# First-FFN result gather for batch 1: accumulate-DMA straight into the residual tiles in place of the row ring and the Vector add

A Trainium2 kernel in raw Bass, reviewed for correctness before it was run.

## The reference

~~~python
import numpy as np
import jax
import jax.numpy as jnp
def _softmax(x, axis=-1):
    return jax.nn.softmax(x, axis=axis)
def _gelu(x):
    return jax.nn.gelu(x, approximate=True)
def _silu(x):
    return jax.nn.silu(x)
def _sigmoid(x):
    return jax.nn.sigmoid(x)
def _layernorm(x, axis=-1, eps=1e-05):
    m = jnp.mean(x, axis=axis, keepdims=True)
    v = jnp.var(x, axis=axis, keepdims=True)
    return (x - m) / jnp.sqrt(v + eps)
def _scatter_add(tgt, idx, src, axis=0):
    return tgt.at[idx].add(src)
def _segment_sum(src, seg, n):
    return jax.ops.segment_sum(src, seg, n)
kernel_name = 'mk_macaron_d1_jaxref_r4_98a085'
def setup_inputs(seed: int=0):
    np.random.seed(seed)
    _w = jnp.asarray
    def _L0_attn_setup():
        import jax, jax.numpy as jnp
        import numpy as np
        B, T = (4, 512)
        D_MODEL = 256
        N_HEADS = 8
        HEAD_DIM = 64
        KV_LRANK = 64
        def _orthogonalize_per_head(w):
            chunks = w.reshape(N_HEADS, HEAD_DIM, D_MODEL)
            def ns(m):
                A = m @ m.T
                Bm = 1.5 * jnp.eye(HEAD_DIM, dtype=m.dtype) - 0.5 * A
                return Bm @ m
            return jax.vmap(ns)(chunks).reshape(w.shape)
        key = jax.random.key(seed)
        ks = jax.random.split(key, 6)
        def lin(k, out_dim, in_dim):
            bound = 1.0 / np.sqrt(in_dim)
            return jax.random.uniform(k, (out_dim, in_dim), jnp.float32, -bound, bound)
        Wq = _orthogonalize_per_head(lin(ks[0], N_HEADS * HEAD_DIM, D_MODEL))
        return {'x': jax.random.normal(ks[1], (B, T, D_MODEL), jnp.float32), 'Wq': Wq, 'Wkv_down': lin(ks[2], KV_LRANK, D_MODEL), 'Wk_up': lin(ks[3], N_HEADS * HEAD_DIM, KV_LRANK), 'Wv_up': lin(ks[4], N_HEADS * HEAD_DIM, KV_LRANK), 'Wo': lin(ks[5], D_MODEL, N_HEADS * HEAD_DIM)}
    _L0_attn_in = _L0_attn_setup()
    def _L0_ffn_setup():
        import jax, jax.numpy as jnp
        import numpy as np
        B, S, H, I, E = (2, 1024, 256, 128, 8)
        key = jax.random.key(seed)
        ks = jax.random.split(key, 5)
        scale_h = 1.0 / np.sqrt(H)
        scale_i = 1.0 / np.sqrt(I)
        return {'hidden_states': jax.random.normal(ks[0], (B, S, H), dtype=jnp.float32), 'gate_w': jax.random.normal(ks[1], (E, H), dtype=jnp.float32) * scale_h, 'w_gate': jax.random.normal(ks[2], (E, I, H), dtype=jnp.float32) * scale_h, 'w_up': jax.random.normal(ks[3], (E, I, H), dtype=jnp.float32) * scale_h, 'w_down': jax.random.normal(ks[4], (E, H, I), dtype=jnp.float32) * scale_i}
    _L0_ffn_in = _L0_ffn_setup()
    _d = {'L0_attn_x': _L0_attn_in['x'], 'L0_attn_Wq': _L0_attn_in['Wq'], 'L0_attn_Wkv_down': _L0_attn_in['Wkv_down'], 'L0_attn_Wk_up': _L0_attn_in['Wk_up'], 'L0_attn_Wv_up': _L0_attn_in['Wv_up'], 'L0_attn_Wo': _L0_attn_in['Wo'], 'L0_ffn_gate_w': _L0_ffn_in['gate_w'], 'L0_ffn_w_gate': _L0_ffn_in['w_gate'], 'L0_ffn_w_up': _L0_ffn_in['w_up'], 'L0_ffn_w_down': _L0_ffn_in['w_down']}
    _x0 = _d['L0_attn_x']
    _d['L0_attn_x'] = jax.random.normal(jax.random.fold_in(jax.random.key(seed), 1), (4, 1024, 256), dtype=_x0.dtype)
    del _x0
    return _d
def reference(L0_attn_x, L0_attn_Wq, L0_attn_Wkv_down, L0_attn_Wk_up, L0_attn_Wv_up, L0_attn_Wo, L0_ffn_gate_w, L0_ffn_w_gate, L0_ffn_w_up, L0_ffn_w_down):
    def _L0_attn_ref(x, Wq, Wkv_down, Wk_up, Wv_up, Wo):
        import jax, jax.numpy as jnp
        import numpy as np
        B, T = (4, 512)
        D_MODEL = 256
        N_HEADS = 8
        HEAD_DIM = 64
        KV_LRANK = 64
        def _orthogonalize_per_head(w):
            chunks = w.reshape(N_HEADS, HEAD_DIM, D_MODEL)
            def ns(m):
                A = m @ m.T
                Bm = 1.5 * jnp.eye(HEAD_DIM, dtype=m.dtype) - 0.5 * A
                return Bm @ m
            return jax.vmap(ns)(chunks).reshape(w.shape)
        b, t, _ = x.shape
        q = (x @ Wq.T).reshape(b, t, N_HEADS, HEAD_DIM)
        kv_latent = x @ Wkv_down.T
        k = (kv_latent @ Wk_up.T).reshape(b, t, N_HEADS, HEAD_DIM)
        v = (kv_latent @ Wv_up.T).reshape(b, t, N_HEADS, HEAD_DIM)
        scale = HEAD_DIM ** (-0.5)
        scores = jnp.einsum('bqhd,bkhd->bhqk', q, k) * scale
        attn = jax.nn.softmax(scores, axis=-1)
        out = jnp.einsum('bhqk,bkhd->bqhd', attn, v)
        out = out.reshape(b, t, N_HEADS * HEAD_DIM)
        return out @ Wo.T
    def _L0_ffn_ref(hidden_states, gate_w, w_gate, w_up, w_down):
        import jax, jax.numpy as jnp
        import numpy as np
        B, S, H, I, E = (2, 1024, 256, 128, 8)
        b, s, h = hidden_states.shape
        x = hidden_states.reshape(-1, h)
        logits = x @ gate_w.T
        top_v = jnp.max(logits, axis=-1)
        sel = jnp.argmax(logits, axis=-1)
        rw = jax.nn.sigmoid(top_v)
        out = jnp.zeros_like(x)
        n_exp = gate_w.shape[0]
        for e in range(n_exp):
            mask = (sel == e).astype(x.dtype)
            xs = x * (rw * mask)[:, None]
            g = xs @ w_gate[e].T
            u = xs @ w_up[e].T
            out = out + u * jax.nn.silu(g) @ w_down[e].T
        return out.reshape(b, s, h)
    x = L0_attn_x
    x = x + 0.5 * _L0_ffn_ref(_layernorm(x, axis=-1), L0_ffn_gate_w, L0_ffn_w_gate, L0_ffn_w_up, L0_ffn_w_down)
    x = x + _L0_attn_ref(_layernorm(x, axis=-1), L0_attn_Wq, L0_attn_Wkv_down, L0_attn_Wk_up, L0_attn_Wv_up, L0_attn_Wo)
    x = x + 0.5 * _L0_ffn_ref(_layernorm(x, axis=-1), L0_ffn_gate_w, L0_ffn_w_gate, L0_ffn_w_up, L0_ffn_w_down)
    return x
_drawn_inputs = setup_inputs
def setup_inputs(seed=0):
    import zlib
    import numpy as np
    out = dict(_drawn_inputs(seed))
    spreads = {}
    factors = {'L0_attn_Wq': 3.989,
     'L0_attn_Wkv_down': 4.05,
     'L0_attn_Wk_up': 3.821,
     'L0_attn_Wv_up': 3.5,
     'L0_attn_Wo': 3.448}
    for name, (base, spread) in spreads.items():
        noise = np.random.default_rng([zlib.crc32(name.encode()), seed]).standard_normal(out[name].shape)
        drawn = base * np.exp(spread * noise) if base else spread * noise
        out[name] = jnp.asarray(drawn.astype(out[name].dtype))
    for name, factor in factors.items():
        out[name] = (out[name] * factor).astype(out[name].dtype)
    return out
~~~

## The kernel before

This version passed the check below.

Parts that the change does not touch are left out, as marked.

~~~python
from contextlib import ExitStack
import concourse.bass as bass
from concourse import mybir
from concourse.alu_op_type import AluOpType as ALU
ACT = mybir.ActivationFunctionType
F32 = mybir.dt.float32
BF16 = mybir.dt.bfloat16
F32R = mybir.dt.float32r
I32 = mybir.dt.int32
AX_X = mybir.AxisListType.X
ds = bass.ds
P = 128
D = 256
DC = D // P
BATCH = 4
SEQ = 1024
TOK = BATCH * SEQ
NT = TOK // P
HEADS = 8
HD = 64
PAIRS = HEADS // 2
EXPERTS = 8
INNER = 128
SLOT_TILES = NT + EXPERTS
SLOTS = SLOT_TILES * P
EPS = 1e-5
SCALE = HD ** -0.5
HALF = 512
QT = SEQ // P
KT = SEQ // P
STEPS = 2 * KT
BLOCKS = STEPS // 2
MAXES = QT * 2
LOADS = 4
LAG = 3
GROUP = 4
GROUPS = NT // GROUP
QUAD = 32
STORE = 4
STRIDE = 2
FIRST = STRIDE * P
RING = 4
ROW_PAIRS = QT // 2
QUERY_BLOCKS = (3, 4)
LAST_PAIRS = ((0, 7), (1, 0), (1, 7), (2, 0))
BACK_BLOCK = (2, 3)
ROUTE_PAIR = PAIRS - 1
XS = D + 4
SCALE_AT, SHIFT_AT, ID_AT = D, D + 1, D + 2
AHEAD = BATCH // 2 * QT
AHEAD_TILES = AHEAD + EXPERTS - 1
LATE_TILES = NT - AHEAD + EXPERTS - 1
SLOT_TILES_2 = AHEAD_TILES + LATE_TILES
NOWHERE = 1 << 20
RING_2 = AHEAD
LOADING = 8
FIRST_LATE = 6
JOINED = NT // 2
MAX_PIECES = MAXES // BLOCKS
BACK = QT + ROW_PAIRS + 2
TILES = {"f1": SLOT_TILES, "f2": SLOT_TILES_2}
DONE = {"f1": 0, "f2": SLOT_TILES}
TURN = {"a": 1, "b": 2}
FOLD_O = (7, 4)
QUARTERS = HALF // P
PROBS = 4
def build(nc, x_in, gate_t, w_gu, w_dn, w_q, w_k, w_v, w_o_t, w_kvd, out):
    with ExitStack() as ctx:
        def sb(name, shape, dt=F32):
            return ctx.enter_context(nc.sbuf_tensor(name, shape, dt))
        sems = {}
        def sem(name):
            if name not in sems:
                sems[name] = ctx.enter_context(nc.semaphore(name))
            return sems[name]
        scaled_x = nc.dram_tensor("scaled_x", [TOK, D], F32, kind="Internal").ap()
        sorted_y = nc.dram_tensor("sorted_y", [SLOTS, D], F32, kind="Internal").ap()
        sorted_x = nc.dram_tensor("sorted_x", [SLOT_TILES_2 * P, XS], F32, kind="Internal").ap()
# ... lines 79 to 103 left out
        st = sb("st", [P, 8, NT])
        slots = sb("slots", [P, NT], I32)
        slot_row = sb("slot_row", [P, NT], I32)
        token_of = sb("token_of", [P, SLOT_TILES], I32)
# ... lines 108 to 130 left out
        def route_tmp(n):
            return arena_a[:, 6144 + n * 256:6144 + (n + 1) * 256].rearrange("p (t e) -> p t e", e=EXPERTS)
        att_o = arena_b[:, 0:4096].rearrange("p (h n) -> p h n", h=PAIRS)
        probs = [half[:, i * SEQ:(i + 1) * SEQ].rearrange("p (a n) -> p a n", a=2)
                 for half in (arena_b[:, 4096:6144], hot_store) for i in range(2)]
        def kept(k, kt):
            return k * (KT - 1) + kt - 1
        def prob(k, kt):
            return probs[kept(k, kt) % PROBS]
        prob_sum = arena_b[:, 6144:8192].rearrange("p (b a n) -> p b a n", b=2, a=2)
        take_at = [0]
        def take(n, w):
            a = take_at[0]
            take_at[0] += n * w
            return arena_b[:, a:a + n * w].rearrange("p (b n) -> p b n", b=n)
        q_raw, k_raw, v_raw, o_raw = take(PAIRS, D), take(PAIRS, HD), take(PAIRS, HD), take(PAIRS, D)
        rows_back = take(RING, D)
        rows_in = take(RING, D)
        x_col = rows_store[:, 0:2, :]
# ... lines 150 to 163 left out
        EXPERT_ROWS = {"f1": (rows_in, rows_t, silu_g, hid, hid_t), "f2": (scaled_2, rows_t_2, silu_g_2, hid_2, hid_t_2)}
# ... lines 165 to 170 left out
        ps = [ctx.enter_context(nc.psum_tensor(f"ps{i}", [P, 2, HALF], F32)) for i in range(3)]
        ps_o = ctx.enter_context(nc.psum_tensor("ps_o", [P, HALF], F32))
        ps_x = ctx.enter_context(nc.psum_tensor("ps_x", [P, HALF], F32))
# ... lines 174 to 178 left out
        out_tiles = out.rearrange("b (t p) d -> p (b t) d", p=P)
        def x_tile(t):
            return x_res[:, ds(t * XS, D)] if not isinstance(t, int) else x_res[:, t * XS:t * XS + D]
        x_all = x_res[:, :].rearrange("p (t n) -> p t n", n=XS)
        def each(eng, n, body):
# ... lines 184 to 187 left out
        def pe_router(pe):
# ... lines 189 to 192 left out
            def turn(q):
                if q >= 2:
                    pe.wait_ge(sem("x_copied"), DC * (q - 1))
                for c in range(DC):
                    for j in range(GROUP):
                        x = x_tile(GROUP * q + j)[:, c * P:(c + 1) * P]
                        last = nc.tensor.transpose(banks[2 * (q % 2) + c][:, j * P:(j + 1) * P], x, ident[:, :])
                    last.then_inc(sem("x_turned"), 1)
# ... lines 201 to 241 left out
        def dve_router(dve):
# ... lines 243 to 248 left out
            for g in range(LOADS):
                dve.wait_ge(sem(f"x_loaded{g}"), 16)
                for t in range(g * NT // LOADS, (g + 1) * NT // LOADS):
                    tile_stats(t, "f1")
            dve_stats(dve, "f1", 0, NT)
        link_count = [0]
        def link(ins):
            link_count[0] += 1
            ins.then_inc(sem("dve_link"), 1)
            nc.vector.wait_ge(sem("dve_link"), link_count[0])
        def tile_stats(t, tag):
            nc.vector.bn_stats(stats[:, ds(t, 1), :], x_tile(t)).then_inc(sem(f"stats_{tag}"), 1)
        def dve_stats(dve, tag, t0, t1, part=0):
            dve_variance(dve, tag, t0, t1)
# ... lines 263 to 288 left out
        def dve_route(dve, tag):
# ... lines 290 to 308 left out
            dve.wait_ge(sem(f"exp_top_{tag}"), 1)
            link(nc.vector.tensor_scalar(st[:, 3, :], st[:, 3, :], 1.0, None, ALU.add))
            link(nc.vector.reciprocal(st[:, 3, :], st[:, 3, :]))
            nc.vector.tensor_tensor(st[:, 4, :], st[:, 4, :], st[:, 3, :], ALU.mult)
# ... lines 313 to 323 left out
            n, up, end, base, tmp = (small[:, j, :] for j in range(5))
            link(nc.vector.tensor_scalar(n, a[:, NT - 1, :], float(P - 1), None, ALU.add))
            link(nc.vector.tensor_copy(small_i[:, :], n))
            link(nc.vector.tensor_scalar(small_i[:, :], small_i[:, :], 7, 7, ALU.logical_shift_right,
# ... lines 328 to 342 left out
            link(nc.vector.tensor_reduce(top, a, AX_X, ALU.add))
            link(nc.vector.tensor_copy(slots[:, :], top))
            at_row, lo = st[:, 1, :], st[:, 2, :]
            link(nc.vector.tensor_scalar(slot_row[:, :], slots[:, :], 7, 7, ALU.logical_shift_right,
                                         ALU.logical_shift_left))
            link(nc.vector.tensor_copy(at_row, slot_row[:, :]))
# ... lines 349 to 370 left out
            nc.vector.tensor_copy(token_of[:, :], ids).then_inc(sem(f"token_of_{tag}"), 1)
            return u
        def dve_tile_experts(dve, tag, runs):
            tiles = TILES[tag]
# ... lines 375 to 387 left out
            link(nc.vector.tensor_reduce(cnt, cmp_a, AX_X, ALU.add))
            link(nc.vector.tensor_scalar(cnt, cnt, float(EXPERTS - 1), None, ALU.min))
            def digit(j):
                return padded[:, j:j + RING * (groups - 1) + 1:RING]
            link(nc.vector.tensor_copy(code, digit(RING + LAG - 1)))
            for j in range(RING + LAG - 2, -1, -1):
# ... lines 394 to 396 left out
        scratch_a, scratch_b = ps_m
        def scratch(bank, at, n, shape=None):
            v = bank[:, at:at + n * (shape or 1)]
            return v.rearrange("p (t e) -> p t e", e=shape) if shape else v
        def dve_variance_late(dve, g, t0, t1):
            n = t1 - t0
# ... lines 403 to 441 left out
        def dve_weight_late(dve, g, t0, t1):
            weight = scratch(scratch_b, 192, t1 - t0)
            dve.wait_ge(sem("exp_top_late"), TURN[g])
            link(nc.vector.tensor_scalar(weight, st[:, 3, t0:t1], 1.0, None, ALU.add))
            link(nc.vector.reciprocal(weight, weight))
            nc.vector.tensor_tensor(x_all[:, t0:t1, SCALE_AT], weight, st[:, 4, t0:t1], ALU.mult) \
# ... lines 448 to 450 left out
        def dve_slots_late(dve, g, t0, t1, slot0, ends):
# ... lines 452 to 460 left out
            dve.wait_ge(sem("ranks_kept_late"), TURN[g])
            link(nc.vector.tensor_scalar(u, ranks[:, n, :], float(P - 1), None, ALU.add))
            link(nc.vector.tensor_copy(small_i[:, :], u))
            link(nc.vector.tensor_scalar(small_i[:, :], small_i[:, :], 7, 7, ALU.logical_shift_right,
# ... lines 465 to 476 left out
            if slot0:
                link(nc.vector.tensor_scalar(base, base, float(slot0), None, ALU.add))
            link(nc.vector.tensor_tensor(chosen, ranks[:, 0:n, :], base.unsqueeze(1).to_broadcast(wide), ALU.add))
            link(nc.vector.tensor_tensor(chosen, chosen, hot_late[:, 0:n, :], ALU.mult))
            link(nc.vector.tensor_reduce(top, chosen, AX_X, ALU.add))
            nc.vector.tensor_copy(slots[:, t0:t1], top).then_inc(sem("slots_late"), 1)
        def pe_ranks_late(pe, g, n):
            pe.wait_ge(sem("halves_made"), 2)
# ... lines 485 to 496 left out
        def pe_pair_turn(pe, n):
            for c in range(DC):
                for j in range(2):
                    t = 2 * n + j
                    x = x_res[:, ds(t * XS + c * P, P)] if not isinstance(t, int) else x_all[:, t, c * P:(c + 1) * P]
                    last = nc.tensor.transpose(ps_x[:, (2 * c + j) * P:(2 * c + j + 1) * P], x, ident[:, :])
            last.then_inc(sem("pair_turned"), 1)
# ... lines 504 to 522 left out
        def dve_back(dve, m):
            dve.wait_ge(sem("back_turned"), m + 1)
            to = logits[:, ds(m * QT * EXPERTS, QT * EXPERTS)] if not isinstance(m, int) \
                else logits[:, m * QT * EXPERTS:(m + 1) * QT * EXPERTS]
            nc.vector.tensor_copy(to.rearrange("p (i j e) -> p i j e", i=PAIRS, j=2),
                                  ps_x[:, 0:2 * P].rearrange("p (j i w) -> p j i w", j=2, w=QUAD)[:, :, :, 0:EXPERTS]
# ... lines 529 to 552 left out
        def act_scaled_rows(act, tag):
            act.wait_ge(sem(f"scale_{tag}"), 1)
            def body(i, first):
                for k in range(RING):
                    if not first:
                        act.wait_ge(sem(f"stored{k}_{tag}"), 16 * i)
                    for j in range(2):
                        t = 2 * (RING * i + k) + j
                        nc.scalar.activation(rows_store[:, k, j * D:(j + 1) * D], x_tile(t), ACT.Identity,
                                             bias=st[:, 5, ds(t, 1)], scale=st[:, 4, ds(t, 1)]) \
                            .then_inc(sem(f"scaled_{tag}"), 1)
# ... lines 564 to 579 left out
        def pool_sorted_rows(pool, tag):
# ... lines 581 to 583 left out
            for t in range(SLOT_TILES):
                k = t % RING
                if t >= RING:
                    pool.wait_ge(sem("in_turned"), t - RING + 1)
                pool.indirect_dma_start(rows_in[:, k, :], None, scaled_x[:, :],
                                        bass.IndirectOffsetOnAxis(ap=token_of[:, t:t + 1], axis=0)) \
                    .then_inc(sem(f"in{k}_{tag}"), 16)
        def old(t, n):
            return not isinstance(t, int) or t >= n
        def expert_tiles(eng, tag, tile):
            for t in range(TILES[tag] + LAG + 1):
                tile(t, t % RING_2, t < TILES[tag])
        def pe_experts(pe, tag):
            source, turned, _, hidden, hidden_t = EXPERT_ROWS[tag]
            def in_range(t):
                return not isinstance(t, int) or 0 <= t < TILES[tag]
            def turn(t, k):
                if tag == "f1":
                    pe.wait_ge(sem(f"in{k % RING}_f1"),
                               16 * (t // RING + 1) if isinstance(t, int) else (t - k % RING) * 4 + 16)
                else:
                    pe.wait_ge(sem("scaled_f2"), t + 1)
                if old(t, 2):
# ... lines 607 to 656 left out
        def act_experts(act, tag):
            silu_out = EXPERT_ROWS[tag][2]
            def in_range(t):
                return not isinstance(t, int) or 0 <= t < TILES[tag]
            def y_out(t, k):
                act.wait_ge(sem("down"), t + 1)
                if old(t, RING):
                    act.wait_ge(sem(f"y_stored{k}_f1"), 16 * (t // RING) if isinstance(t, int) else (t - k) * 4)
                nc.scalar.activation(y_rows[:, k, :], banks[6 + k % 2][:, 0:D], ACT.Copy, scale=0.5) \
                    .then_inc(sem("y_ready_f1"), 1)
# ... lines 667 to 672 left out
            def store(t, k):
                row = t * P if isinstance(t, int) else act.snap(t * P)
                act.wait_ge(sem("y_ready_f1"), t + 1)
                act.dma_start(sorted_y[ds(row, P), :], y_rows[:, k, :]).then_inc(sem(f"y_stored{k}_f1"), 16)
            def scale_in(t, k):
                act.wait_ge(sem(f"in{t % LOADING}_f2"), 16 * (t // LOADING + 1))
# ... lines 679 to 697 left out
        def dve_experts(dve, tag):
            _, turned, silu_in, hidden, hidden_t = EXPERT_ROWS[tag]
            def in_range(t):
                return not isinstance(t, int) or 0 <= t < TILES[tag]
            def copy_in(t, k):
                dve.wait_ge(sem("in_turned"), t + 1 + DONE[tag])
# ... lines 704 to 723 left out
            def tile(t, k, ahead):
                if in_range(t):
                    gated(t, k)
                if in_range(t + 2):
                    copy_in(t + 2, (k + 2) % RING_2)
                if in_range(t - 1):
                    copy_hidden(t - 1, (k - 1) % RING_2)
                if tag == "f2" and in_range(t - LAG):
                    finish_row(t - LAG, (k - LAG) % RING_2)
            copy_in(0, 0)
            copy_in(1, 1)
            expert_tiles(dve, tag, tile)
        def pool_scatter(pool, g, t):
            pool.indirect_dma_start(sorted_x[:, :], bass.IndirectOffsetOnAxis(ap=slots[:, t:t + 1], axis=0),
                                    x_all[:, t, :], None).then_inc(sem(f"sorted_{g}"), 16)
        def pool_row_out(pool, t):
            rows, k = out.rearrange("b s d -> (b s) d"), t % RING_2
            pool.wait_ge(sem("y_ready_f2"), t + 1)
            pool.indirect_dma_start(rows, bass.IndirectOffsetOnAxis(ap=rows_in_2[:, k, ID_AT:ID_AT + 1].bitcast(I32),
                                                                    axis=0),
                                    y_rows_2[:, t % LOADING, :], None, bounds_check=TOK - 1, oob_is_err=False) \
                .then_inc(sem(f"row_out{t % LOADING}"), 16)
        def pool_late(pool):
            pool.wait_ge(sem("blanked"), 64)
            pool.wait_ge(sem("scale_late"), 2)
            pool.wait_ge(sem("slots_late"), 1)
            for t in range(AHEAD):
                pool_scatter(pool, "a", t)
            pool.wait_ge(sem("scale_late"), 4)
            pool.wait_ge(sem("slots_late"), 2)
            late = list(range(AHEAD, NT))
            for t in late[:FIRST_LATE]:
                pool_scatter(pool, "b", t)
            for t in range(SLOT_TILES_2):
                pool_row_out(pool, t)
                if t < len(late) - FIRST_LATE:
                    pool_scatter(pool, "b", late[FIRST_LATE + t])
        def sp_sorted_rows(sp):
            sp.wait_ge(sem("sorted_a"), 16 * AHEAD)
            for t in range(SLOT_TILES_2):
                if t == AHEAD_TILES:
                    sp.wait_ge(sem("sorted_b"), 16 * (NT - AHEAD))
                if t >= LOADING:
                    sp.wait_ge(sem(f"in{t % LOADING}_f2"), 16 * (t // LOADING))
                if t >= RING_2:
                    sp.wait_ge(sem(f"row_out{t % LOADING}"), 16 * ((t - RING_2) // LOADING + 1))
                sp.dma_start(rows_in_2[:, t % RING_2, :], sorted_x[t * P:(t + 1) * P, :]) \
                    .then_inc(sem(f"in{t % LOADING}_f2"), 16)
            for k in range(LOADING):
                sp.wait_ge(sem(f"row_out{k}"), 16 * len(range(k, SLOT_TILES_2, LOADING)))
        def pool_gather(pool):
            for k in range(RING):
                pool.wait_ge(sem(f"y_stored{k}_f1"), 16 * (SLOT_TILES // RING))
            for t in range(JOINED):
                k = t % RING
                if t >= RING:
                    pool.wait_ge(sem("ffn_added"), t - RING + 1)
                if t == QT:
                    pool.memset(shift_row.bitcast(F32), 0.0).then_inc(sem("q_fill"), 1)
                    pool.memset(shift_ones.bitcast(F32), 0.0).then_inc(sem("q_fill"), 1)
                    pool.wait_ge(sem("q_fill"), 2)
                    for a in range(2):
                        pool.memset(shift_ones[a * HD:a * HD + 1, :].bitcast(F32), 1.0).then_inc(sem("q_fill"), 1)
                pool.indirect_dma_start(rows_back[:, k, :], None, sorted_y[:, :],
                                        bass.IndirectOffsetOnAxis(ap=slots[:, t:t + 1], axis=0)) \
                    .then_inc(sem(f"gathered{k}"), 16)
        def pool_join(pool, t):
            pool.indirect_dma_start(x_tile(t), None, sorted_y[:, :],
                                    bass.IndirectOffsetOnAxis(ap=slots[:, t:t + 1], axis=0), compute_op=ALU.add) \
                .then_inc(sem(f"joined{(t - JOINED) // GROUP}"), 16)
        def dve_gathered(dve, i, k):
            t = RING * i + k
            dve.wait_ge(sem(f"gathered{k}"), 16 * i + 16)
            nc.vector.tensor_tensor(x_tile(t), rows_back[:, k, :], x_tile(t), ALU.add).then_inc(sem("ffn_added"), 1)
            dve.wait_ge(sem("ffn_added"), t + 1)
            tile_stats(t, "att")
        def dve_joined(dve, g):
            dve.wait_ge(sem(f"joined{g}"), 16 * GROUP)
            for t in range(JOINED + g * GROUP, JOINED + (g + 1) * GROUP):
                tile_stats(t, "att")
        def pe_queries(pe, slot, c, tokens, bank):
            for d in range(DC):
                last = nc.tensor.matmul(bank, w_qk[:, d, slot, :], xn_t[:, d, ds(tokens, HALF)],
                                        start=(d == 0), stop=(d == DC - 1))
            last.then_inc(sem("q_made"), 1)
        def act_queries(act, slot, c, n, bank):
            act.wait_ge(sem("q_made"), n + 1)
            nc.scalar.activation(q_hi[:, slot, c * HALF:(c + 1) * HALF], bank, ACT.Copy).then_inc(sem("q_hi"), 1)
        def dve_queries(dve, slot, c, n, bank):
            cols = slice(c * HALF, (c + 1) * HALF)
            dve.wait_ge(sem("q_hi"), n + 1)
            nc.vector.tensor_tensor(q_lo[:, slot, cols], bank, q_hi[:, slot, cols].bitcast(F32), ALU.subtract) \
                .then_inc(sem("q_lo"), 1)
        def pe_max(pe, slot, m, keys, taken, bank):
            qt, half = m // 2, m % 2
            if taken:
                pe.wait_ge(sem("max_taken"), taken)
            for a, h in enumerate(head_rows):
                last = nc.tensor.matmul(bank[:, a, :], q_hi[h, slot, qt * P:(qt + 1) * P],
                                        keys[h, half * HALF:(half + 1) * HALF], start=True, stop=True)
            last.then_inc(sem("max_scores"), 1)
        def dve_max(dve, m, n, bank):
            dve.wait_ge(sem("max_scores"), n + 1)
            nc.vector.tensor_reduce(maxes[:, 2 * m:2 * m + 2], bank[:, :, :], AX_X, ALU.max) \
                .then_inc(sem("max_taken"), 1)
        def dve_shift(dve, n, u, c):
            dve.wait_ge(sem("max_taken"), n)
            cols = slice(c * QT, (c + 1) * QT)
            halves = maxes[:, c * MAXES:(c + 1) * MAXES].rearrange("p (q h a) -> p a q h", h=2, a=2)
            if not isinstance(u, int) or u > 0:
                dve.wait_ge(sem("shift_turned"), u)
            nc.vector.tensor_reduce(top_q[:, cols].rearrange("p (a q) -> p a q", a=2), halves, AX_X, ALU.max) \
                .then_inc(sem("shift_made"), 1)
        def pe_shift(pe, u, c):
            pe.wait_ge(sem("shift_made"), u + 1)
            nc.tensor.transpose(ps_x[0:QT, 0:P], top_q[:, c * QT:(c + 1) * QT], ident[:, :]) \
                .then_inc(sem("shift_turned"), 1)
        def act_shift(act, u, c):
            act.wait_ge(sem("shift_turned"), u + 1)
            nc.scalar.activation(shift_t[:, c, :], ps_x[0:QT, 0:P], ACT.Copy, scale=-1.0) \
                .then_inc(sem("shift_copied"), 1)
        def sp_shift(sp, u, c):
            sp.wait_ge(sem("shift_copied"), u + 1)
            for a in range(2):
                sp.dma_start(shift_row[a * HD:a * HD + 1, c * HALF:(c + 1) * HALF].bitcast(F32),
                             shift_t[a * QT // 2:(a + 1) * QT // 2, c, :].bitcast(F32)) \
                    .then_inc(sem(f"shift_placed{c}"), 16)
        def dve_norm_rows(dve, nb, i):
            n = ROW_PAIRS * nb + i
            if not isinstance(n, int) or n >= 2:
                dve.wait_ge(sem("rows_turned"), n - 1)
            for j in range(2):
                t = QT * nb + 2 * i + j
                nc.vector.tensor_scalar(row_pairs[:, i % 2, j * D:(j + 1) * D], x_tile(t), st[:, 4, ds(t, 1)],
                                        st[:, 5, ds(t, 1)], ALU.mult, ALU.add).then_inc(sem("rows_ready"), 1)
        def act_norm_rows(act, nb, i):
            act.wait_ge(sem("rows_turned"), ROW_PAIRS * nb + i - 1)
            for j in range(2):
                t = QT * nb + 2 * i + j
                nc.scalar.activation(row_pairs[:, i % 2, j * D:(j + 1) * D], x_tile(t), ACT.Identity,
                                     bias=st[:, 5, ds(t, 1)], scale=st[:, 4, ds(t, 1)]).then_inc(sem("rows_ready"), 1)
        def pe_turn_rows(pe, nb, i, bank):
# ... lines 866 to 909 left out
        STEP_B = PAIRS * STEPS
        SUM_B = PAIRS * 2 * (KT - 1)
        NORM_B = PAIRS * 2 - 1 + QUARTERS
        def pe_attention(pe):
# ... lines 914 to 931 left out
            def batch(b):
                first_batch = isinstance(b, int) and b == 0
                last_batch = isinstance(b, int) and b == BATCH - 1
                def pair_at(p, d):
                    if last_batch:
                        return LAST_PAIRS.index((p, d)) if (p, d) in LAST_PAIRS else None
                    return p if d == BLOCKS - 1 and not first_batch else None
                def max_next(p):
                    return not (last_batch and p == PAIRS - 1)
                def queries_next(p):
                    return not (last_batch and p >= PAIRS - 2)
                def scores(p, s):
                    c, kt = s // KT, s % KT
# ... lines 945 to 962 left out
                def values(p, s):
# ... lines 964 to 968 left out
                    for a, h in enumerate(head_rows):
                        src = prob_sum[:, c, a, :] if kt == 0 else prob(2 * p + c, kt)[:, a, :]
                        last = nc.tensor.matmul(ps_o[h, :], latent_now[:, kt, :], src,
                                                start=(kt == 0), stop=(kt == KT - 1))
# ... lines 973 to 988 left out
                def before_values(p, d):
# ... lines 990 to 1002 left out
                    i = pair_at(p, d)
                    if i is not None:
                        if d == BLOCKS - 1:
                            shift_copied(2 * g + 2)
                        logits_kept()
                        pe_pair_turn(pe, PAIRS * (b - 1) + i)
                def after_values(p, d):
                    g = PAIRS * b + p
                    if pair_at(p, d) is not None:
                        pe_pair_logits(pe, PAIRS * (b - 1) + pair_at(p, d), pair_at(p, d))
                        made[0] = pair_at(p, d) + 1
# ... lines 1014 to 1027 left out
                    if d == 1:
# ... lines 1029 to 1031 left out
                        if p:
                            if not last_batch and p in (1, 2):
                                pe.wait_ge(sem("lat_rows"), 2 * (b + 1) + p)
                            else:
                                shift_copied(2 * g)
                            logits_kept()
# ... lines 1038 to 1041 left out
                    if d in QUERY_BLOCKS and queries_next(p):
# ... lines 1043 to 1045 left out
                        elif p == 0 and not last_batch:
                            pe.wait_ge(sem("columns_ready"), ROW_PAIRS * (b + 2))
                        else:
                            shift_copied(2 * g + 1)
                        tokens = (b + 1 if p >= PAIRS - 2 else b) * SEQ + c * HALF
                        pe_queries(pe, (p + 2) % PAIRS, c, tokens, ps_x[:, :])
                    if d == 5:
                        if queries_next(p):
                            queries_split(p, 1)
                        else:
                            shift_copied(2 * g + 1)
                        logits_kept()
# ... lines 1058 to 1065 left out
                for p in range(PAIRS):
                    for d in range(BLOCKS):
                        todo = list(range(d * MAX_PIECES, (d + 1) * MAX_PIECES)) if max_next(p) else []
                        def piece():
                            if todo:
                                m = todo.pop(0)
                                if m == 0:
                                    pe.wait_ge(sem("q_lo"), 2 * PAIRS * b + 2 * (p + 1) + 2)
                                pe_max(pe, (p + 1) % PAIRS, m, keys_max_next if p == PAIRS - 1 else keys_max_now,
                                       MAXES * PAIRS * b + MAXES * (p + 1) + m, ps[2])
                        before_values(p, d)
# ... lines 1077 to 1088 left out
                def project(t):
                    if t >= 2:
                        pe.wait_ge(sem("att_added"), QT * b + t - 1)
                    else:
                        pe.wait_ge(sem("max_taken"), MAXES * PAIRS * b + MAXES * (PAIRS + (not last_batch)))
                    pe.wait_ge(sem("normed"), NORM_B * b + 2 * PAIRS - 1 + max(t - QUARTERS + 1, 0))
# ... lines 1095 to 1127 left out
        def act_attention(act):
            act_std(act, "att", 0, QT)
            for i in range(ROW_PAIRS):
                act_columns(act, 0, i, banks[i])
            for j in range(2):
                act_latents(act, 0, j, banks[4 + j])
            for n in range(4):
                act_queries(act, n // 2, n % 2, n, banks[n])
            act_std(act, "att", QT, JOINED, 1)
            act_shift(act, 0, 0)
            act.wait_ge(sem("row_scale_att"), 2)
            def batch(b):
                first_batch = isinstance(b, int) and b == 0
                last_batch = isinstance(b, int) and b == BATCH - 1
                def pair_at(p, d):
                    if last_batch:
                        return LAST_PAIRS.index((p, d)) if (p, d) in LAST_PAIRS else None
                    return p if d == BLOCKS - 1 and not first_batch else None
                def max_next(p):
                    return not (last_batch and p == PAIRS - 1)
                def queries_next(p):
                    return not (last_batch and p >= PAIRS - 2)
                def exps(p, s):
                    c, kt = s // KT, s % KT
# ... lines 1152 to 1154 left out
                    if kt == 0:
                        if p:
                            act.wait_ge(sem("denoms"), 2 * PAIRS * b + 2 * (p - 1) + c + 1)
                    else:
                        used_sum = kept(k, kt) - PROBS
                        used_val = used_sum // (KT - 1) * KT + used_sum % (KT - 1) + 1
                        if used_sum >= 0:
                            act.wait_ge(sem("summed"), SUM_B * b + used_sum + 1)
                            act.wait_ge(sem("valued"), STEP_B * b + used_val + 1)
                    dst = prob_sum[:, c, :, :] if kt == 0 else prob(k, kt)
                    nc.scalar.activation(dst, ps_s[n % 2][:, :, :], ACT.Exp, scale=SCALE).then_inc(sem("exp_done"), 1)
                def copy_o(p, c):
# ... lines 1167 to 1174 left out
                def before_values(p, d):
# ... lines 1176 to 1182 left out
                    if d == 2:
                        act_shift(act, 2 * (PAIRS * b + p) + 1, 1)
                    if pair_at(p, d) is not None:
                        act_pair_cols(act, PAIRS * (b - 1) + pair_at(p, d), pair_at(p, d))
                def after_values(p, d):
# ... lines 1188 to 1230 left out
                if first_batch:
                    act_std(act, "att", JOINED, NT, 2)
                    act.wait_ge(sem("row_scale_att"), 3)
                if last_batch:
# ... lines 1235 to 1241 left out
        def dve_attention(dve):
            def gathered(t):
                dve_gathered(dve, t // RING, t % RING)
            for t in range(QT):
                gathered(t)
            dve_stats(dve, "att", 0, QT)
            for i in range(ROW_PAIRS):
                dve_norm_rows(dve, 0, i)
                gathered(QT + i)
            for j in range(2):
                dve_keys(dve, 0, j, banks[4 + j])
                gathered(QT + ROW_PAIRS + j)
            for j in range(2):
                dve_latent_rows(dve, 0, j, banks[4 + j])
            def queries(n):
                dve_queries(dve, n // 2, n % 2, n, banks[n])
            for t in range(BACK, JOINED):
                gathered(t)
            queries(0)
            queries(1)
            dve_variance(dve, "att", QT, JOINED)
            for m in range(MAXES):
                dve_max(dve, m, m, ps[2 - 2 * (m % 2)])
                if m == 1:
                    dve_scale(dve, "att", QT, JOINED, 1)
                if m in (3, 6):
                    queries(m // 3 + 1)
                if m == MAXES // 2 - 1:
                    dve_shift(dve, MAXES // 2, 0, 0)
            def batch(b):
                first_batch = isinstance(b, int) and b == 0
                last_batch = isinstance(b, int) and b == BATCH - 1
                def pair_at(p, d):
                    if last_batch:
                        return LAST_PAIRS.index((p, d)) if (p, d) in LAST_PAIRS else None
                    return p if d == BLOCKS - 1 and not first_batch else None
                def max_next(p):
                    return not (last_batch and p == PAIRS - 1)
                def queries_next(p):
                    return not (last_batch and p >= PAIRS - 2)
                inverses = 2 * (2 * PAIRS - 1) + QUARTERS
                def invert(p, c, first, n, done):
# ... lines 1284 to 1292 left out
                def norm_part(p, d):
                    if d == 1 and p:
                        normalize(p - 1, 0, 0, HALF)
                    if d in (2, 3) and p:
                        invert(p - 1, 1, (d - 2) * HALF // 2, HALF // 2, 4 * p if d == 3 else 0)
                    if d == 4 and p:
                        normalize(p - 1, 1, 0, HALF)
                    if d in (6, 7):
                        invert(p, 0, (d - 6) * HALF // 2, HALF // 2, 4 * p + 2 if d == 7 else 0)
                for p in range(PAIRS):
                    g = PAIRS * b + p
                    for d in range(BLOCKS):
                        todo = list(range(d * MAX_PIECES, (d + 1) * MAX_PIECES)) if max_next(p) else []
                        def pieces(n):
                            for m in todo[:n]:
# ... lines 1308 to 1315 left out
                        norm_part(p, d)
                        if pair_at(p, d) is not None:
                            dve_pair_keep(dve, PAIRS * (b - 1) + pair_at(p, d), pair_at(p, d))
                        if last_batch and (p, d) == (BACK_BLOCK[0], BACK_BLOCK[1] + 1):
# ... lines 1320 to 1338 left out
                def add_projected(t):
                    dve.wait_ge(sem("projected"), QT * b + t + 1)
                    x = x_tile(b * QT + t)
                    nc.vector.tensor_tensor(x, x, ps_m[t % 2][:, 0:D], ALU.add).then_inc(sem("att_added"), 1)
                    dve.wait_ge(sem("att_added"), QT * b + t + 1)
                    tile_stats(b * QT + t, "f2")
                if not first_batch and not last_batch:
                    dve_back(dve, b - 1)
                normalize(PAIRS - 1, 0, 0, HALF)
                for t in range(QT):
# ... lines 1349 to 1353 left out
                    if first_batch and t == 3:
                        dve_variance(dve, "att", JOINED, NT)
                    if first_batch and t == 5:
                        dve_scale(dve, "att", JOINED, NT, 2)
            for b in range(BATCH):
                batch(b)
            dve.wait_ge(sem("att_added"), NT)
        def pool_attention(pool):
            def batch(b):
                first_batch = isinstance(b, int) and b == 0
                for p in range(PAIRS):
                    for c in range(2):
                        for kt in range(1, KT):
# ... lines 1367 to 1369 left out
                            if kt == 1:
                                pool.wait_ge(sem("valued"), STEP_B * b + n)
                            else:
                                pool.wait_ge(sem("summed"), SUM_B * b + k * (KT - 1) + kt - 1)
                            t = prob_sum[:, c, :, :].rearrange("p a n -> p (a n)")
# ... lines 1375 to 1526 left out
_OUT = ((BATCH, SEQ, D), "float32")
def kernel(L0_attn_x, L0_attn_Wq, L0_attn_Wkv_down, L0_attn_Wk_up, L0_attn_Wv_up, L0_attn_Wo,
# ... lines 1529 to 1532 left out
    def rows(w):
        w = np.asarray(w)
        return w.reshape(-1, P, w.shape[-1]).transpose(1, 0, 2)
    gu = np.concatenate([np.asarray(L0_ffn_w_gate), np.asarray(L0_ffn_w_up)], axis=1)
    arrays = {
        "x_in": np.asarray(L0_attn_x),
# ... lines 1539 to 1549 left out
    args = [nc.dram_tensor(name, a.shape, F32, kind="ExternalInput").ap() for name, a in arrays.items()]
    out = nc.dram_tensor("out", _OUT[0], F32, kind="ExternalOutput").ap()
    build(nc, *args, out)
    r = run_bass_kernel_spmd(nc, [arrays], core_ids=[0])
    return r.results[0]["out"]
~~~

## The change

The first FFN's sorted output has to be added back to the residual `x`. Tiles 0 to 7 keep the old path, a gather into the `rows_back` ring followed by a Vector add. Tiles 8 to 15 now use an indirect DMA with `compute_op=ALU.add` directly into `x_tile(t)`, as `pool_join` already does for tiles 16 to 31. This takes eight adds and their waits off the Vector engine and lets the Pool queue issue those transfers without waiting for ring slots.

~~~diff
--- before.py
+++ after.py
@@ -775,26 +775,34 @@
             for k in range(RING):
                 pool.wait_ge(sem(f"y_stored{k}_f1"), 16 * (SLOT_TILES // RING))
             for t in range(JOINED):
                 k = t % RING
-                if t >= RING:
+                if RING <= t < QT:
                     pool.wait_ge(sem("ffn_added"), t - RING + 1)
                 if t == QT:
                     pool.memset(shift_row.bitcast(F32), 0.0).then_inc(sem("q_fill"), 1)
                     pool.memset(shift_ones.bitcast(F32), 0.0).then_inc(sem("q_fill"), 1)
                     pool.wait_ge(sem("q_fill"), 2)
                     for a in range(2):
                         pool.memset(shift_ones[a * HD:a * HD + 1, :].bitcast(F32), 1.0).then_inc(sem("q_fill"), 1)
-                pool.indirect_dma_start(rows_back[:, k, :], None, sorted_y[:, :],
-                                        bass.IndirectOffsetOnAxis(ap=slots[:, t:t + 1], axis=0)) \
-                    .then_inc(sem(f"gathered{k}"), 16)
+                if t < QT:
+                    pool.indirect_dma_start(rows_back[:, k, :], None, sorted_y[:, :],
+                                            bass.IndirectOffsetOnAxis(ap=slots[:, t:t + 1], axis=0)) \
+                        .then_inc(sem(f"gathered{k}"), 16)
+                else:
+                    pool.indirect_dma_start(x_tile(t), None, sorted_y[:, :],
+                                            bass.IndirectOffsetOnAxis(ap=slots[:, t:t + 1], axis=0),
+                                            compute_op=ALU.add).then_inc(sem(f"gathered{k}"), 16)
         def pool_join(pool, t):
             pool.indirect_dma_start(x_tile(t), None, sorted_y[:, :],
                                     bass.IndirectOffsetOnAxis(ap=slots[:, t:t + 1], axis=0), compute_op=ALU.add) \
                 .then_inc(sem(f"joined{(t - JOINED) // GROUP}"), 16)
         def dve_gathered(dve, i, k):
             t = RING * i + k
             dve.wait_ge(sem(f"gathered{k}"), 16 * i + 16)
+            if t >= QT:
+                tile_stats(t, "att")
+                return
             nc.vector.tensor_tensor(x_tile(t), rows_back[:, k, :], x_tile(t), ALU.add).then_inc(sem("ffn_added"), 1)
             dve.wait_ge(sem("ffn_added"), t + 1)
             tile_stats(t, "att")
         def dve_joined(dve, g):
~~~

## The check

The check is the build for the chip, then a run in the instruction-level simulator with its race detector on. The run must end, and the outputs must be finite and agree with the reference within bounds. The ways it can end:

A. it passes
B. a data race: two accesses to the same memory (SBUF, PSUM or DRAM) that nothing orders, a PSUM bank conflict among them
C. a semaphore race: a wait that different increments can meet, or an increment or clear that is not ordered with a wait and can change what the wait sees
D. deadlock or hang: instructions wait on each other for ever, whether the build finds the cycle, the simulator stops, or the run times out
E. NaN or inf turns up in an output or on the way
F. wrong values: finite, but they differ from the reference by more than the check allows
G. a read of memory that was never written or still holds another tile's data, or an access out of bounds
H. the build refuses the kernel: no space, an operand or instruction that the hardware rules do not allow, or a check of the builder such as low-precision accumulation
I. the chip stops the program with an error

## The review, before the run

**Semaphores `gathered0` to `gathered3` (most at risk).** Each is incremented by 16 for four tiles. `gathered0` serves t = 0, 4, 8, 12, and DVE waits for 16, 32, 48, 64 (`16 * i + 16`). The totals match, so the question is which transfers can be in flight together.

Before, Pool issued tile t only after `ffn_added >= t - RING + 1`. DVE posts that increment after its own wait on `gathered{k}` for tile t-4. That one wait freed the ring slot and also ensured that the previous wait on the semaphore had passed before new increments could arrive.

Now the guard is `if RING <= t < QT`. The last wait Pool makes is at t = 7, for `ffn_added >= 4`, which proves only that tiles 0 to 3 were consumed. Tiles 4 to 7 may still be in flight. Pool then waits on `q_fill` for its own memsets, which says nothing about `gathered{k}`, and issues t = 8 to 15 with no further wait.

For `gathered0`, the value is 16 after tile 0. DVE waits for 32 for tile 4, while tiles 4, 8 and 12 can all be adding to it. The Trainium skill's DMA page says that a DMA's 16 comes as single increments from engines that finish independently, and that two DMAs in flight on one semaphore can satisfy a wait before the first has landed. Twelve increments from tile 4 plus four from tile 8 already make 32. DVE would then add `rows_back[:, 0, :]` with part of tile 4 missing. The wait for 48 (tile 8) has the same flaw against tile 12, and so do the other three semaphores. Sharing the Pool queue does not order completions.

Other code in the kernel respects this rule. `sp_sorted_rows` waits on `in{t % LOADING}_f2` before reusing that semaphore, even for t = 8 to 15, whose slots are fresh. `pool_join` shares one semaphore among four DMAs, but DVE waits for the full `16 * GROUP`, which is unambiguous. The new code has neither protection.

**`rows_back` ring.** Only tiles 0 to 7 write it now. Tiles 4 to 7 wait for `ffn_added` 1 to 4, so slot reuse is still ordered. The new DMAs do not touch the ring.

**`x_tile(8..15)`.** Earlier readers (router transposes, f1 statistics, `act_scaled_rows`) precede the `y_stored{k}_f1` waits at the head of `pool_gather` through the routing and expert chain. `pool_join` relies on the same chain. The later reader, `tile_stats`, relies only on the `gathered{k}` wait, which is ambiguous for tiles 8 to 11, so a data race is possible as a consequence.

**`ffn_added` counts.** The total falls from 16 to 8. The visible waits need at most 4 on Pool and `t + 1` with t < 8 on DVE. A hidden wait for a larger value would hang, but none is visible.

**`shift_row` and `shift_ones` memsets.** They used to follow `ffn_added >= 5` and now follow 4. An alias whose safety hung on tile 4 alone is unlikely.

**DVE order.** Tiles 8 to 11 run in the row-normalisation loop, 12 and 13 beside `dve_keys`, and 14 and 15 after (`BACK` = 14). Each is called once, and the early return still posts `stats_att`.

**Build and numerics.** An fp32 accumulating indirect DMA on Pool with the same operands already exists in `pool_join`. Each token reads one slot row and each destination is named once. The fp32 sum is the same.

**Least trusted place:** the unguarded issue of t = 8 to 15 on `gathered{k}`, set against `dve.wait_ge(sem(f"gathered{k}"), 16 * i + 16)`. Pool has no wait that closes it. A detector that follows ordering rather than one lucky timing should report it at the semaphore.

Chances: A 8%, B 7%, C 78%, D 3%, E 0.5%, F 1.5%, G 1%, H 0.5%, I 0.5%.

Forecast: C

## The result

The version failed with a semaphore race.

~~~text
SemaphoreRace: Pool (I-553) increments semaphore 151:gathered0 from 32 to 48 and is not ordered after DVE (I-2137)'s wait for it >= 32, which can be met by Pool (I-533) (incremented it to 32) and also by this update: on hardware the wait may pass after either.
~~~

## The repair

A later version passed the same check. Against the failing version:

~~~diff
--- before.py
+++ after.py
@@ -785,29 +785,31 @@
                     for a in range(2):
                         pool.memset(shift_ones[a * HD:a * HD + 1, :].bitcast(F32), 1.0).then_inc(sem("q_fill"), 1)
                 if t < QT:
                     pool.indirect_dma_start(rows_back[:, k, :], None, sorted_y[:, :],
                                             bass.IndirectOffsetOnAxis(ap=slots[:, t:t + 1], axis=0)) \
                         .then_inc(sem(f"gathered{k}"), 16)
                 else:
                     pool.indirect_dma_start(x_tile(t), None, sorted_y[:, :],
                                             bass.IndirectOffsetOnAxis(ap=slots[:, t:t + 1], axis=0),
-                                            compute_op=ALU.add).then_inc(sem(f"gathered{k}"), 16)
+                                            compute_op=ALU.add).then_inc(sem(f"ahead{t // GROUP}"), 16)
         def pool_join(pool, t):
             pool.indirect_dma_start(x_tile(t), None, sorted_y[:, :],
                                     bass.IndirectOffsetOnAxis(ap=slots[:, t:t + 1], axis=0), compute_op=ALU.add) \
                 .then_inc(sem(f"joined{(t - JOINED) // GROUP}"), 16)
         def dve_gathered(dve, i, k):
             t = RING * i + k
-            dve.wait_ge(sem(f"gathered{k}"), 16 * i + 16)
             if t >= QT:
+                if k == 0:
+                    dve.wait_ge(sem(f"ahead{i}"), 16 * GROUP)
                 tile_stats(t, "att")
                 return
+            dve.wait_ge(sem(f"gathered{k}"), 16 * i + 16)
             nc.vector.tensor_tensor(x_tile(t), rows_back[:, k, :], x_tile(t), ALU.add).then_inc(sem("ffn_added"), 1)
             dve.wait_ge(sem("ffn_added"), t + 1)
             tile_stats(t, "att")
         def dve_joined(dve, g):
             dve.wait_ge(sem(f"joined{g}"), 16 * GROUP)
             for t in range(JOINED + g * GROUP, JOINED + (g + 1) * GROUP):
                 tile_stats(t, "att")
         def pe_queries(pe, slot, c, tokens, bank):
             for d in range(DC):
~~~

## Which parts matter

Each of these was run through the same check:

- only the part of the repair at lines 794 to 794 (from `compute_op=ALU.add).then_inc(sem(f"gathered{k}"), 16)`) of the failing version: deadlocked ("DeadlockException: Deadlock detected! / simulate(): machine quiescent with 64 timeline(s) still parked — deadlock: /   core 0 I-2180: parked on SemWait { wait: SyncWait { sync_type: semaphore, id: 151, ant_name: Some("gathered0"), wait_mode: sem_ge_imm, wait_value: Some(48), wait_reg: None }, receive_overhead_ns: 7 }")
- only the part of the repair at lines 801 to 805 (from `dve.wait_ge(sem(f"gathered{k}"), 16 * i + 16)`) of the failing version: failed with a semaphore race, as before

## Why

**The fault.** In `pool_gather`, the tiles 8 to 15 still post to the ring's semaphores, `.then_inc(sem(f"gathered{k}"), 16)`. Pool's guard was narrowed to `if RING <= t < QT`. The wait that kept successive DMAs on one semaphore apart is therefore gone for those tiles, while the sharing remains.

With `k = t % RING` and `RING = 4`, `gathered0` receives increments from t = 0 (to 16), t = 4 (to 32), t = 8 (to 48) and t = 12 (to 64). DVE waits with `16 * i + 16`, so 32 is the wait for tile 4.

- The step from 16 to 32 is ordered. Pool issues t = 4 after `ffn_added >= 1`, and DVE posts that only after its wait for 16.
- The step from 32 to 48 is not. Before t = 8, Pool's last wait on DVE is at t = 7, for `ffn_added >= 4`, which shows only that tiles 0 to 3 were added. The `q_fill` wait concerns Pool's own memsets.

The tool's message matches this count. I-533 brought the semaphore to 32, so it is the second increment, t = 4. I-553 takes it from 32 to 48, so it is the third, t = 8. Nothing places I-553 after DVE's wait for 32. By the code, the wait for 48 against t = 12 and the other three semaphores have the same shape. The tool printed only the one pair.

**The repair.** Two parts belong together.

- The DMA now posts to `sem(f"ahead{t // GROUP}")`, so tiles 8 to 11 use `ahead2` and tiles 12 to 15 use `ahead3`.
- `dve_gathered` waits for `16 * GROUP` = 64 on `ahead{i}` once, at `k == 0`. Its old `gathered{k}` wait moves below the early return.

Four DMAs of 16 make exactly 64, and nothing else shown posts to these semaphores. The wait can be met only when all four have landed, so their order no longer matters. The tiles with k = 1 to 3 follow that wait in DVE's own order. `gathered{k}` then gets only 16 and 32, which `ffn_added` orders. This cures the ordering and does not merely quiet the check. The early issue of t = 8 to 15 is kept, and the guard line is unchanged.

**The runs of parts.** Neither half passes alone.

- With only line 794 changed, `gathered0` stops at 32. In code order DVE passes tiles 0 to 7, then reaches tile 8 in the `dve_norm_rows` loop and waits for `gathered0` at 48. That increment has moved to `ahead2`, so no instruction holds it back; none exists. The tool shows `wait_value: Some(48)` on `gathered0`.
- With only lines 801 to 805 changed, tiles 8 to 15 still post to `gathered{k}`, and the semaphore race remains. By the code the `ahead{i}` waits would also have no increment, but the check stopped at the race.

Putting back the old guard `if t >= RING` alone would not do (not run). Tiles from 8 on no longer post `ffn_added`, so its total is 8, while t = 12 would wait for 9.

**Not settled.** The runs do not show whether a particular timing gives wrong values in the failing version, nor which further pairs the tool would have named.

## On a chip

It could do real harm on a chip. The Trainium skill's page "DMA: Bandwidth & Descriptors" says each of a DMA's engines posts its own increment, and that on trn2 two DMAs in flight on one semaphore were seen to let a wait pass before the first had landed. Here DVE could add a `rows_back` slot that still holds part of tile 0's rows in place of tile 4's; no chip run of this kernel is shown.

## The review in hindsight

The review forecast C, and the tool named the same semaphore, wait and pair of tiles.

The step that decided it was looking for Pool's last wait on DVE before t = 8: "The last wait Pool makes is at t = 7, for `ffn_added >= 4`, which proves only that tiles 0 to 3 were consumed." It had first worked out that the removed wait did two jobs, freeing the ring slot and keeping later increments behind the earlier wait. The change had made only the first job unnecessary. It then showed with numbers how 32 could be reached early: 16 from tile 0, twelve from tile 4 and four from tile 8.

Its comparison with `pool_join`, where DVE waits for the full `16 * GROUP`, is the form the repair took. Its `ffn_added` count, falling from 16 to 8, also bears on why the old guard could not simply be put back. No real flaw shows.

## What to carry to other kernels

When a change drops a buffer and with it the wait that guarded the buffer, list what else that wait ordered, above all successive DMAs that add to one semaphore. For a wait on part of a semaphore's total, check that the next DMA on it is issued after that wait has passed, or after the DMAs that it counts are known to have landed, for example by the issuing engine's own wait for the same count, as in `sp_sorted_rows`. If it is not, give each DMA in flight a semaphore of its own, or wait once for the whole group's total. Move the increment and its wait together: here one without the other deadlocked or still raced.
